# A change to a kernel

A Trainium2 kernel in raw Bass. Each change is traced through the code before it is run; then its result is given, and at the end why.

## The inputs

The reference program's inputs, by name, type and shape:

~~~text
x: float32 [64, 32, 512]
cond_128: float32 [64, 128]
fside_S_0: float32 [32]
L0_cond_W0: float32 [128, 128]
L0_cond_b0: float32 [128]
L0_cond_W1: float32 [128, 128]
L0_cond_b1: float32 [128]
L0_cond_W2: float32 [128, 8]
L0_cond_b2: float32 [8]
L0_cond_weight: float32 [8, 32, 32, 1]
L0_cond_bias_k: float32 [8, 32]
L0_attn_in_proj_w: float32 [10304, 512]
L0_attn_conv_weight: float32 [6144, 4]
L0_attn_conv_bias: float32 [6144]
L0_attn_dt_bias: float32 [64]
L0_attn_A_log: float32 [64]
L0_attn_D: float32 [64]
L0_attn_norm_weight: float32 [4096]
L0_attn_out_proj_w: float32 [512, 4096]
L0_cond2_weight: float32 [32, 8, 9]
L0_cond2_c_weight: float32 [32, 128]
L0_ffn_weight: float32 [512, 512]
L0_ffn_bias: float32 [512]
L0_ffn_centroids: float32 [64, 512]
L0_ffn_assignments: int32 [512]
~~~

## The kernel

This version passes the check below. Parts that the changes do not touch are left out, as marked.

~~~python
from contextlib import ExitStack
import concourse.bass as bass
from concourse import mybir
from concourse.alu_op_type import AluOpType as ALU
F32 = mybir.dt.float32
FR = mybir.dt.float32r
I32 = mybir.dt.int32
ACT = mybir.ActivationFunctionType
AX = mybir.AxisListType
NT = 16
NS = 32
XP = 520
RW = 3
RO = 2
C_ID, C_U, C_GM, C_WM, C_ONE, C_R, C_V, C_B4, C_T16, C_IOTA, C_END = 0, 128, 256, 384, 512, 640, 768, 800, 804, 820, 821
P_CW, P_CB, P_D, P_NW, P_B0, P_B1, P_DTB, P_AL, P_FS, P_END = 0, 192, 240, 272, 304, 305, 306, 307, 308, 309
ATANH = (0.3333333366025886, 0.19999853166420317, 0.14296178984803795, 0.10853288028800023, 0.11612164156967222)
GELU_IN = 128 + 128 + 64 + 8
class Queue:
    def __init__(self, book, step=1):
        self.items, self.book = [], book
    def wait(self, kind, key):
        self.items.append(("wait", kind, key))
    def op(self, fn, kind=None, key=None, step=1):
        if kind is not None:
            events = self.book.setdefault(kind, {})
            assert key not in events, (kind, key)
            events[key] = (len(events) + 1) * step
        self.items.append(("op", fn, kind, step))
    def emit(self, eng, sems):
        seen = {}
        for it in self.items:
            if it[0] == "wait":
                v = self.book[it[1]][it[2]]
                if seen.get(it[1], 0) < v:
                    eng.wait_ge(sems[it[1]], v)
                    seen[it[1]] = v
            else:
                ins = it[1](eng)
                if it[2] is not None:
                    ins.then_inc(sems[it[2]], it[3])
def adaln_attn_ffn_kernel(nc, x, emb, gin, b2, wbank, biask, w_in, w_dt, w_out, prm, cst, cw4, ctxw,
                          w_ffn, b_ffn, asg, x2s, out):
    ctx = ExitStack()
    with ctx:
        def sb(name, shape, dt=F32):
            return ctx.enter_context(nc.sbuf_tensor(name, shape, dt))
        acc = sb("acc", [128, NT, XP])
# ... lines 49 to 54 left out
        yh = sb("yh", [128, 2, 512], FR)
# ... lines 56 to 81 left out
        y = sb("y", [128, 2, 512])
        yq = sb("yq", [128, 512])
        yg = sb("yg", [128, 512])
        ysum = sb("ysum", [128, 256])
        yss = sb("yss", [128, 2, 128])
# ... lines 87 to 89 left out
        C = sb("C", [128, C_END])
        P = sb("P", [128, P_END])
        AW = sb("AW", [128, NT, 32])
        bd2 = sb("bd", [128, 2, 128])
        abh2 = sb("ab", [64, 2, 128], FR)
        sm = sb("sm", [64, 64])
        scol = sb("scol", [128, 1])
        gin_t = y[:, 0, 0:GELU_IN]
        w4 = sb("w4", [128, 3, 32])
        cxb = sb("cxb", [128, NT])
        s4 = sb("s4", [128, 8])
        pmx = sb("pmx", [128, 64])
        ex = sb("ex", [128, 2, 64])
        PS = ctx.enter_context(nc.psum_tensor("PS", [128, 8, 512], F32))
        PP, PT, PG, PY, PO = (0, 1, 4), 2, 3, (5, 6), (7, 7, 5, 6)
        SEG = (7, 6)
# ... lines 106 to 111 left out
        def bc(a, *shape):
            return a.to_broadcast(list(shape))
        sp.op(lambda e: e.dma_start(gin_t, gin), "ld_g", 0, 16)
        sp.op(lambda e: e.dma_start(P[:, :], prm), "ld_p", 0, 16)
# ... lines 116 to 121 left out
        for T in range(4):
            sp.op(lambda e, T=T: e.dma_start(acc[:, T, 4:516], x[T]), f"ld_x0{T}", 0, 16)
        early = RW
        for m in range(early):
            sp.op(lambda e, m=m: e.dma_start(rw[:, m, :], w_in[m]), f"ld_w{m}", (0, m), 16)
        sp.op(lambda e: e.dma_start(cb[:, 0, 0:256], w_dt), "ld_wd", 0, 16)
        sp.op(lambda e: e.dma_start(y[:, 1, 0:96], cw4), "ld_c4", 0, 16)
        sp.op(lambda e: e.dma_start(yq[:, 0:128], ctxw), "ld_cx", 0, 16)
        for c in range(1, 4):
            sp.op(lambda e, c=c: e.dma_start(acc[:, 4 * c:4 * c + 4, 4:516], x[4 * c:4 * c + 4].rearrange("t p d -> p t d")),
                  f"ld_x{c}", 0, 16)
        def load_w(u, m):
            q = 10 * u + m
            if q >= RW:
                qq = q - RW
                sp.wait("w_lo", (qq // 10, qq % 10))
                sp.wait("w_hi", (qq // 10, qq % 10))
            sp.op(lambda e: e.dma_start(rw[:, q % RW, :], w_in[(10 * (u % 8) + m)]), f"ld_w{q % RW}", (u, m), 16)
        def load_o(u, j):
            q = 4 * u + j
            if q >= RO:
                qq = q - RO
                sp.wait("o_lo", (qq // 4, qq % 4))
                sp.wait("o_hi", (qq // 4, qq % 4))
            sp.op(lambda e: e.dma_start(ro[:, q % RO, :], w_out[4 * (u % 8) + j]), f"ld_o{q % RO}", (u, j), 16)
        def split_w_hi(u, m):
            q = 10 * u + m
            act.wait(f"ld_w{q % RW}", (u, m))
            if u >= 1:
                act.wait("proj", (2 * u - 1, m))
            act.op(lambda e: e.copy(wh[:, m, :], rw[:, q % RW, :]), "w_hi", (u, m))
        def split_w_lo(u, m):
            q = 10 * u + m
            pool.wait("w_hi", (u, m))
            pool.op(lambda e: e.tensor_tensor(wl[:, m, :], rw[:, q % RW, :], f(wh[:, m, :]), ALU.subtract), "w_lo", (u, m))
        def split_o_hi(u, j):
            q, c = 4 * u + j, P_NW + 4 * (u % 8) + j
            act.wait(f"ld_o{q % RO}", (u, j))
            if u >= 1:
                act.wait("O", (2 * u - 1, 3))
            act.op(lambda e: e.mul(oh[:, j, :], ro[:, q % RO, :], P[:, c:c + 1]), "o_hi", (u, j))
        def split_o_lo(u, j):
            q, c = 4 * u + j, P_NW + 4 * (u % 8) + j
            dve.wait("o_hi", (u, j))
            dve.op(lambda e: e.scalar_tensor_tensor(out=ol[:, j, :], in0=ro[:, q % RO, :], scalar=P[:, c:c + 1],
                                                    in1=f(oh[:, j, :]), op0=ALU.mult, op1=ALU.subtract), "o_lo", (u, j))
        dve.op(lambda e: e.memset(mh[:, :], -0.5), "mh", 0)
        dve.op(lambda e: e.memset(Lt[:, 0:512], 1.0), "fill", 0)
        dve.wait("fill", 0)
        dve.op(lambda e: e.tensor_copy(yh[:, 0, :], Lt[:, 0:512]), "ones", 0)
        def keep_busy(times):
            pe.wait("ones", 0)
            for _ in range(times):
                pe.op(lambda e: e.matmul(PS[:, SEG[0], :], yh[:, 0, 0:128], yh[:, 0, :], start=True, stop=True))
        act.wait("mh", 0)
        act.op(lambda e: e.activation(s4[:, 7:8], mh[:, 0:1], ACT.Gelu), "table", 0)
        dve.op(lambda e: e.memset(acc[:, :, 0:4], 0.0), "pad", 0)
        dve.op(lambda e: e.memset(acc[:, :, 516:520], 0.0), "pad", 1)
        dve.wait("ld_c", 0)
        dve.op(lambda e: e.tensor_copy(onr, C[0:64, C_ONE:C_ONE + 128]), "uf", 0)
        dve.op(lambda e: e.tensor_copy(uf[:, :], C[:, C_U:C_U + 128]), "uf", 1)
        W0, W1, eT, W2 = gin_t[:, 0:128], gin_t[:, 128:256], gin_t[:, 256:320], gin_t[:, 320:328]
        h1, h2 = yg[:, 0:64], yg[:, 64:128]
        keep_busy(4)
        pe.wait("ld_g", 0)
        pe.op(lambda e: e.matmul(PS[:, PT, 0:64], W0, eT, start=True, stop=True), "mlp", 0)
        act.wait("mlp", 0)
        act.wait("ld_p", 0)
        act.op(lambda e: e.activation(h1, PS[:, PT, 0:64], ACT.Gelu, bias=P[:, P_B0:P_B0 + 1]), "mlpa", 0)
        keep_busy(1)
        pe.wait("mlpa", 0)
        pe.op(lambda e: e.matmul(PS[:, PG, 0:64], W1, h1, start=True, stop=True), "mlp", 1)
        act.wait("mlp", 1)
        act.op(lambda e: e.activation(h2, PS[:, PG, 0:64], ACT.Gelu, bias=P[:, P_B1:P_B1 + 1]), "mlpa", 1)
        keep_busy(1)
        pe.wait("mlpa", 1)
        pe.op(lambda e: e.matmul(PS[0:64, PT, 0:8], h2, W2, start=True, stop=True), "mlp", 2)
        dve.wait("mlp", 2)
        dve.wait("ld_b2", 0)
        lg, eb, att, nm1, sm1, rc1 = sm[:, 8:16], sm[:, 16:24], sm[:, 24:32], sm[:, 32:33], sm[:, 33:34], sm[:, 34:35]
        dve.op(lambda e: e.tensor_tensor(lg, PS[0:64, PT, 0:8], b2t, ALU.add), "sx", 0)
        dve.wait("sx", 0)
        dve.op(lambda e: e.tensor_reduce(nm1, lg, AX.X, ALU.max, negate=True), "sx", 1)
        act.wait("sx", 1)
        act.op(lambda e: e.activation(eb, lg, ACT.Exp, bias=nm1, accum_out=sm1), "sxe", 0)
        dve.wait("sxe", 0)
        dve.op(lambda e: e.reciprocal(rc1, sm1), "sx", 2)
        dve.wait("sx", 2)
        dve.op(lambda e: e.tensor_scalar(att, eb, rc1, None, ALU.mult), "sx", 3)
        dve.wait("sx", 3)
        attx = cb[0:64, 1, 0:128].rearrange("p (t k) -> p t k", t=16)
        dve.op(lambda e: e.tensor_tensor(attx, bc(att.rearrange("p (o k) -> p o k", o=1), 64, 16, 8),
                                         bc(C[0:64, C_T16:C_T16 + 16].rearrange("p (t o) -> p t o", o=1), 64, 16, 8),
                                         ALU.mult), "sx", 4)
        keep_busy(6)
        pe.wait("sx", 4)
        pe.wait("ld_bk", 0)
        pe.op(lambda e: e.matmul(PS[:, PY[0], 0:128], C[0:64, C_R:C_R + 128], cb[0:64, 1, 0:128], start=True, stop=True), "mix", 0)
        pe.op(lambda e: e.transpose(PS[0:8, PY[1], 0:64], att, C[0:64, C_ID:C_ID + 64]), "mix", 1)
        attr = big[:, 4096:4224].rearrange("p (t k) -> p t k", t=16)
        attT = pb[0:8, 64:128]
        dve.wait("mix", 0)
        dve.op(lambda e: e.tensor_copy(big[:, 4096:4224], PS[:, PY[0], 0:128]), "mx", 0)
        dve.wait("mix", 1)
        dve.op(lambda e: e.tensor_copy(attT, PS[0:8, PY[1], 0:64]), "mx", 1)
        keep_busy(1)
        pe.wait("mx", 1)
        pe.op(lambda e: e.matmul(PS[0:64, PG, 64:96], attT, bkt, start=True, stop=True), "mix", 2)
        def mixing_weights_pool(c):
            pool.wait("mx", 0)
            pool.wait("ld_wb", 0)
            tmp = big[:, 1024 * c:1024 * c + 1024].rearrange("p (t o k) -> p t o k", t=4, o=32)
            pool.op(lambda e: e.tensor_tensor(
                tmp, bc(attr[:, 4 * c:4 * c + 4, :].rearrange("p t (o k) -> p t o k", o=1), 128, 4, 32, 8),
                bc(wb.rearrange("p (u o) k -> p u o k", u=1), 128, 4, 32, 8), ALU.mult), "mxp", (c, 8))
            for k in (4, 2, 1):
                dst = tmp[:, :, :, 0:k] if k > 1 else AW[:, 4 * c:4 * c + 4, :].rearrange("p t (o k) -> p t o k", k=1)
                pool.wait("mxp", (c, 2 * k))
                pool.op(lambda e, k=k, dst=dst: e.tensor_tensor(dst, tmp[:, :, :, 0:k], tmp[:, :, :, k:2 * k], ALU.add),
                        "mxp", (c, k))
        def mixing_weights_part(T, c):
            n = c - T
            attp = PS[:, PY[0], 0:128].rearrange("p (t k) -> p t k", t=16)
            tmp = big[:, 256 * T:256 * c].rearrange("p (t o k) -> p t o k", t=n, o=32)
            dve.op(lambda e: e.tensor_tensor(
                tmp, bc(attp[:, T:c, :].rearrange("p t (o k) -> p t o k", o=1), 128, n, 32, 8),
                bc(wb.rearrange("p (u o) k -> p u o k", u=1), 128, n, 32, 8), ALU.mult), "mxt", T)
            dve.wait("mxt", T)
            dve.op(lambda e: e.tensor_reduce(AW[:, T:c, :], tmp, AX.X, ALU.add), "awt", T)
        def bias_split():
            dve.wait("mix", 2)
            dve.op(lambda e: e.tensor_copy(agbh, PS[0:64, PG, 64:96]), "mx", 2)
            dve.wait("mx", 2)
            dve.op(lambda e: e.tensor_tensor(agbl, PS[0:64, PG, 64:96], f(agbh), ALU.subtract), "mx", 3)
        def side_inputs():
            dve.wait("ld_c4", 0)
            dve.op(lambda e: e.tensor_tensor(w4[:, :, :].rearrange("p q o -> p (q o)"), y[:, 1, 0:96], C[:, C_WM:C_WM + 96],
                                             ALU.mult), "w4", 0)
            pe.wait("ld_cx", 0)
            pe.wait("mx", 0)
            pe.op(lambda e: e.matmul(PS[:, PY[0], 128:192], yq[:, 0:128], eT, start=True, stop=True), "cx", 0)
            cxt = yq[:, 128:192].rearrange("p (t b) -> p t b", b=4)
            dve.wait("cx", 0)
            dve.op(lambda e: e.tensor_tensor(cxt, PS[:, PY[0], 128:192].rearrange("p (t b) -> p t b", b=4),
                                             bc(C[:, C_B4:C_B4 + 4].rearrange("p (o b) -> p o b", o=1), 128, 16, 4), ALU.mult),
                   "cxm", 0)
            dve.wait("cxm", 0)
            dve.op(lambda e: e.tensor_reduce(yq[:, 192:208], cxt, AX.X, ALU.add), "cxm", 1)
            dve.wait("cxm", 1)
            dve.op(lambda e: e.tensor_scalar(cxb[:, :], yq[:, 192:208], P[:, P_FS:P_FS + 1], None, ALU.add), "cxm", 2)
        def dt_weights():
            act.wait("ld_wd", 0)
            act.op(lambda e: e.copy(wdh[:, :], cb[:, 0, 0:256]), "wd", 0)
            dve.wait("wd", 0)
            dve.op(lambda e: e.tensor_tensor(wdl[:, :], cb[:, 0, 0:256], f(wdh[:, :]), ALU.subtract), "wdl", 0)
        def decay_rates():
            dve.wait("ld_p", 0)
            dve.op(lambda e: e.tensor_scalar(s4[:, 0:1], P[:, P_AL:P_AL + 1], 80.0, None, ALU.min), "al", 0)
            act.wait("al", 0)
            act.op(lambda e: e.activation(s4[:, 1:2], s4[:, 0:1], ACT.Exp), "rate", 0)
            dve.wait("rate", 0)
            dve.op(lambda e: e.tensor_scalar(scol[:, :], s4[:, 1:2], -1.0, None, ALU.mult), "al", 1)
        def X_bank(T):
            return (PT, PO[0], PY[1], PP[2], PY[0], PO[0], PY[1], PY[0])[T] if T < 8 else PT
        def X_dve(T):
            bd = bd2[:, T % 2, :]
            if T >= 2:
                dve.wait("X", T - 2)
            dve.wait(*(("awt", min(T, 1)) if T < 4 else ("mxp", (T // 4, 1))))
            dve.op(lambda e: e.tensor_tensor(
                bd.rearrange("p (b o) -> p b o", b=4), bc(AW[:, T:T + 1, :], 128, 4, 32),
                bc(C[:, C_B4:C_B4 + 4].rearrange("p (b o) -> p b o", o=1), 128, 4, 32), ALU.mult), "bd", T)
            dve.wait("mx", 3)
            for b, src, kind in ((abh2, agbh, "ab"), (abl2, agbl, "abl")):
                dve.op(lambda e, b=b, src=src: e.tensor_tensor(
                    b[:, T % 2, :].rearrange("p (b o) -> p b o", b=4), bc(f(src).rearrange("p (u o) -> p u o", u=1), 64, 4, 32),
                    bc(C[0:64, C_ID + 4 * T:C_ID + 4 * T + 4].rearrange("p (b o) -> p b o", o=1), 64, 4, 32), ALU.mult), kind, T)
        def X_pe(T, free):
            bd, bank = bd2[:, T % 2, :], X_bank(T)
            pe.wait("uf", 0)
            pe.wait("bd", T)
            pe.wait("ab", T)
            pe.wait("abl", T)
            pe.wait(f"ld_x0{T}" if T < 4 else f"ld_x{T // 4}", 0)
            for w in free:
                pe.wait(*w)
            for b, first in ((abh2, True), (abl2, False)):
                pe.op(lambda e, b=b, first=first: e.matmul(PS[:, bank, :].rearrange("p (k t) -> p k t", k=4), onr,
                                                           bc(b[:, T % 2, :].rearrange("p (k t) -> p k t", k=1), 64, 4, 128),
                                                           start=first, stop=False))
            for k in range(4):
                fn = lambda e, k=k: e.matmul(PS[:, bank, 128 * k:128 * k + 128], acc[:, T, 4 + 128 * k:132 + 128 * k],
                                             bd, start=False, stop=(k == 3))
                pe.op(fn, "X", T) if k == 3 else pe.op(fn)
        def X_split(T, dst_h=None):
            a = 128 * (T % 8)
            src = PS[:, X_bank(T), :].rearrange("p (k t) -> p k t", k=4)
            act.wait("X", T)
            act.op(lambda e: e.copy(xh[:, :, a:a + 128], src), "xh", T)
            dve.wait("xh", T)
            dve.op(lambda e: e.tensor_tensor(xl[:, :, a:a + 128], src, f(xh[:, :, a:a + 128]), ALU.subtract), "xl", T)
        def D_bank(b):
            return PT if b == 0 else PY[0]
        def D_pe(b, free):
            a = 512 * (b % 2)
# ... lines 327 to 342 left out
            def step(fn):
                if count[0]:
                    dve.wait("dch", (b, count[0] - 1))
                dve.op(fn, "dch", (b, count[0]))
                count[0] += 1
# ... lines 348 to 362 left out
            def plus_max():
                dve.wait("dre", (b, 0))
                step(lambda e: e.scalar_tensor_tensor(out=dr[:, :], in0=dr[:, :], scalar=2.0, in1=d, op0=ALU.mult, op1=ALU.add))
            def last():
                dve.wait("al", 1)
                dve.wait("dch", (b, count[0] - 1))
                dve.op(lambda e: e.tensor_scalar(da[:, :], dr[:, :], scol[:, :], -120.0, ALU.mult, ALU.max), "dsp", b)
# ... lines 370 to 378 left out
        def DT_pe(b, free):
            pe.wait("dsp", b)
            for w in free:
                pe.wait(*w)
            for i, src in enumerate((dr[:, 0:128], dr[:, 128:256], da[:, 0:128], da[:, 128:256])):
                fn = lambda e, i=i, src=src: e.transpose(PS[:, SEG[0], 128 * i:128 * i + 128], src, ident)
                pe.op(fn, "DT", b) if i == 3 else pe.op(fn)
        def DT_split(b):
            a = 4 * (b % 2)
            turned = lambda t: t[:, a:a + 4, :].rearrange("p (r i) c -> p i r c", r=2)
            dt, av_ = (PS[:, SEG[0], k:k + 256].rearrange("p (i r c) -> p i r c", i=2, r=2) for k in (0, 256))
            act.wait("DT", b)
            act.op(lambda e: e.copy(turned(dtt), dt), "dtt", b)
            act.op(lambda e: e.copy(turned(ah), av_), "ah", b)
            dve.wait("ah", b)
            dve.op(lambda e: e.tensor_tensor(turned(al), av_, f(turned(ah)), ALU.subtract), "alo", b)
        shared = [("mx", 3)]
        def who(n):
            return n // 16, (n % 16) // 2, n % 2
# ... lines 398 to 419 left out
        def evac(n, m):
# ... lines 421 to 424 left out
            if m < 6:
# ... lines 426 to 429 left out
                if z == 0:
                    act.wait("mx", 1)
                    act.wait("wd", 0)
                    act.wait("mix", 2)
# ... lines 434 to 437 left out
            else:
                act.wait(*(("yg", (n - 1, 3)) if n >= 1 else ("mxp", (3, 1))))
                act.op(lambda e: e.activation(gate[:, m - 6, :], PS[:, bank, :], ACT.Silu), "ev", (n, m))
        def taps(n, m):
# ... lines 442 to 468 left out
        def xsd_op(n, j):
            half, g, tb = who(n)
            act.wait("silu", (n, 2 + j))
            act.wait(*(("y", (n - 1, 3)) if n >= 1 else ("mxp", (3, 1))))
            c = P_D + 4 * g + j
            act.op(lambda e: e.mul(xsd[:, j, :], xs[:, j, :], P[:, c:c + 1]), "xsd", (n, j))
# ... lines 475 to 487 left out
        def seg(n):
# ... lines 489 to 493 left out
            for r in range(2):
                if n >= 1:
                    pe.wait("acc", (n - 1, 1 + 2 * r))
                else:
                    pe.wait("xl", 5 + r)
# ... lines 499 to 501 left out
        def expo(n):
            for r in range(2):
                act.wait("seg", (n, r))
                if n >= 1:
                    act.wait("M", (n - 1, 3))
                act.op(lambda e, r=r: e.activation(Lt[:, 512 * r:512 * r + 512], PS[:, SEG[r], :], ACT.Exp), "L", (n, r))
# ... lines 508 to 539 left out
        def M_dve(n, i):
            r = i % 2
            if i >= 2 or n >= 1:
                dve.wait("Y", divmod(4 * n + i - 2, 4))
            dve.wait("L", (n, i // 2))
            dve.wait("Gm", (n, i))
            dve.op(lambda e: e.tensor_tensor(
                Mb[:, r], bc(Lt[:, 256 * i:256 * i + 256].rearrange("p (h o t) -> p h o t", h=8, o=1), 128, 8, 4, 32),
                bc(gmt[:, r, :].rearrange("p (o q t) -> p o q t", o=1, q=4), 128, 8, 4, 32), ALU.mult), "M", (n, i))
        def Y(n, i):
# ... lines 550 to 556 left out
            elif n >= 1:
                pe.wait("acc", (n - 1, 2))
            if i == 0 and n in block_at:
                pe.wait("dsp", block_at[n])
# ... lines 561 to 565 left out
        def y_dve(n, i):
# ... lines 567 to 570 left out
            if z == 0:
                dve.wait("cx", 0)
            if z == 1:
                dve.wait("w4", 0)
            if z >= 2:
                dve.wait("yq", divmod(z - 2, 4))
                dve.wait("yg", divmod(z - 2, 4))
            dve.op(lambda e: e.tensor_tensor(y[:, r, :].rearrange("p (j t) -> p j t", j=4),
                                             PS[:, PY[r], :].rearrange("p (j t) -> p j t", j=4),
# ... lines 580 to 583 left out
            if z >= 1:
                dve.wait("yl", divmod(z - 1, 4))
            dve.op(lambda e: e.tensor_tensor(yg[:, :].rearrange("p (j t) -> p j t", j=4),
                                             y[:, r, :].rearrange("p (j t) -> p j t", j=4),
                                             gate[:, :, a:a + 128], ALU.mult), "yg", (n, i))
        def y_act(n, i):
            z, r = 4 * n + i, i % 2
# ... lines 591 to 593 left out
            if z >= 1:
                act.wait("ys1", divmod(z - 1, 4))
            act.op(lambda e: e.activation(yq[:, :], y[:, r, :], ACT.Square), "yq", (n, i))
            act.wait("yg", (n, i))
            act.wait("seg", (n, 1))
            if z >= 2:
                act.wait("O", divmod(z - 2, 4))
            act.op(lambda e: e.copy(yh[:, r, :], yg[:, :]), "yh", (n, i))
        def y_pool(n, i):
            z, r = 4 * n + i, i % 2
            pool.wait("yq", (n, i))
            if z >= 1:
                pool.wait("ys2", divmod(z - 1, 4))
            pool.op(lambda e: e.tensor_tensor(ysum[:, :], yq[:, 0:256], yq[:, 256:512], ALU.add), "ys1", (n, i))
            pool.wait("ys1", (n, i))
            if z >= 2:
                pool.wait("S", divmod(z - 2, 4))
            pool.op(lambda e: e.tensor_tensor(yss[:, r, :], ysum[:, 0:128], ysum[:, 128:256], ALU.add), "ys2", (n, i))
            pool.wait("yh", (n, i))
            pool.op(lambda e: e.tensor_tensor(yl[:, r, :], yg[:, :], f(yh[:, r, :]), ALU.subtract), "yl", (n, i))
        def S(n, i):
            z, r = 4 * n + i, i % 2
            pe.wait("ys2", (n, i))
            pe.wait(*shared[0])
            shared[0] = ("var", (n, i))
            pe.op(lambda e: e.matmul(PS[:, PG, 256 + 128 * r:384 + 128 * r], yss[:, r, :], C[:, C_ONE:C_ONE + 128],
                                     start=True, stop=True), "S", (n, i))
        def rstd_dve(n, i):
            z, r = 4 * n + i, i % 2
            dve.wait("S", (n, i))
            if z >= 4:
                dve.wait("rs", divmod(z - 4, 4))
            dve.op(lambda e: e.tensor_scalar(vr[:, i:i + 1], PS[:, PG, 256 + 128 * r:257 + 128 * r], 1.0 / 512.0, 1e-5,
                                             ALU.mult, ALU.add), "var", (n, i))
        def rstd_pool(n, i):
            z = 4 * n + i
            pool.wait("var", (n, i))
            pool.wait("mh", 0)
            if z >= 4:
                pool.wait("acc", divmod(z - 4, 4))
            pool.op(lambda e: e.tensor_tensor(rs[:, i:i + 1], vr[:, i:i + 1], mh[:, 0:1], ALU.pow), "rs", (n, i))
        def O(n, i):
            z, r, u = 4 * n + i, i % 2, n // 2
            pe.wait("yh", (n, i))
            pe.wait("yl", (n, i))
            pe.wait("o_lo", (u, 3))
            if i == 0:
                pe.wait("L", (n, 0))
            elif i == 1:
                pe.wait("acc", (n, 0))
            else:
                pe.wait("y", (n, i))
# ... lines 646 to 648 left out
            q = 0
            for j in range(4):
                for v, w in ((yh, oh), (yh, ol), (yl, oh)):
                    fn = lambda e, j=j, v=v, w=w, q=q: e.matmul(PS[:, PO[i], :], v[:, r, 128 * j:128 * j + 128], w[:, j, :],
                                                                start=(q == 0), stop=(q == 11))
                    pe.op(fn, "O", (n, i)) if q == 11 else pe.op(fn)
                    q += 1
        def add_out(n, i):
            half, g, tb = who(n)
            T, r = 8 * half + 4 * tb + i, i % 2
            dve.wait("O", (n, i))
            dve.wait("rs", (n, i))
            dve.wait("X", T)
            if n >= 2 and g >= 1:
                dve.wait("acc", (n - 2, i))
            dve.op(lambda e: e.scalar_tensor_tensor(out=acc[:, T, 4:516], in0=PS[:, PO[i], :], scalar=rs[:, i:i + 1],
                                                    in1=acc[:, T, 4:516], op0=ALU.mult, op1=ALU.add), "acc", (n, i))
        dve.wait("ld_wb", 0)
        dve.wait("mx", 0)
        mixing_weights_part(0, 1)
        bias_split()
        X_dve(0)
        mixing_weights_part(1, 4)
        keep_busy(6)
        for T in range(4):
            if T < 3:
                X_dve(T + 1)
            X_pe(T, [("mx", 1)] if T else [("sx", 0)])
            X_split(T)
            split_w_hi(0, T)
            split_w_lo(0, T)
        mixing_weights_pool(1)
        dt_weights()
        decay_rates()
        side_inputs()
        pace0 = (0, 7, 6, 0, 0, 0, 0, 7, 6, 0)
        pace = (0, 0, 0, 0, 0, 0, 0, 7, 6, 0)
        block_at = {0: 1, 15: 2, 16: 3}
        def X_tile(T, n):
            free = [{4: ("cxm", 0), 5: ("xl", 1), 6: ("xl", 2), 7: ("xl", 4)}.get(T, ("xl", T - 1))]
            if n >= 1:
                free.append(("dtx", (n - 1, 3)))
            X_pe(T, free)
            X_split(T)
        def stage(n):
            real, prev = n < NS, n >= 1
            b = block_at.get(n)
            chain = D_chain(0) if n == 0 else []
            for m in range(10 if real else 7):
                lag = 1
                if b is not None and 0 <= m - lag <= 3:
                    X_dve(4 * b + m - lag)
                if prev:
                    when = dict(O=(1, 3, 4, 5), rstd=(2, 4, 5, 6), acc=(2, 4, 5, 6)) if real else dict(O=(1, 2, 3, 4), rstd=(2, 3, 4, 5),
                                                                                                   acc=(2, 3, 4, 5))
                    at = lambda kind: [i for i in range(4) if when[kind][i] == m]
                    for i in at("rstd"):
# ... lines 706 to 711 left out
                    if m <= 1:
                        A_dve(n - 1, m + 2)
                        M_dve(n - 1, m + 2)
                    for i in at("acc"):
                        add_out(n - 1, i)
                if real:
# ... lines 718 to 732 left out
                if real:
# ... lines 734 to 737 left out
                    if n == 0 and m < 6:
                        split_w_hi(0, m + 4)
                        split_w_lo(0, m + 4)
                    if m < 6:
# ... lines 742 to 753 left out
                    if n % 2 == 1 and n < NS - 1:
                        split_w_hi(n // 2 + 1, m)
                        split_w_lo(n // 2 + 1, m)
                if n == 0 and m in (2, 3):
# ... lines 758 to 761 left out
                if b is not None:
                    if 1 <= m - lag <= 4:
                        X_tile(4 * b + m - 1 - lag, n)
                    if m == 6:
                        D_pe(b, [("acc", (n - 1, 2))] if n >= 1 else [("xl", 7)])
                        chain.extend(D_chain(b))
                if prev:
# ... lines 769 to 788 left out
                if n == NS:
# ... lines 790 to 793 left out
                    if m >= 2:
                        second(m - 2)
        end_n = NS - 1
        def last_acc(T):
            return ("acc", (16 * (T // 8) + 14 + (T // 4) % 2, T % 4))
        def store_x2(T):
            sp.wait(*last_acc(T))
            sp.wait("pad", 1)
            sp.op(lambda e: e.dma_start(x2s[T], acc[:, T, :]), f"sx{T // 4}", T, 16)
        def G_of(T):
            w = (wh, wl)[(T % 4) // 2][:, :, :].rearrange("p a b -> p (a b)").bitcast(F32)
            return w[:, 2068 * (T % 2):2068 * (T % 2) + 2068].rearrange("p (b c) -> p b c", b=4)
        def load_G(T):
            sp.wait(f"sx{T // 4}", 4 * (T // 4) + 3)
            if T < 4:
                sp.wait("proj", (end_n, 4 if T % 2 == 0 else 8))
            else:
                sp.wait("cv", T - 4)
            for j in range(4):
                src = bass.AP(x2s.tensor, T * 128 * XP + j, [[XP, 32], [32 * XP, 4], [1, 517]])
                sp.op(lambda e, j=j, src=src: e.dma_start(G_of(T)[32 * j:32 * j + 32], src), f"ld_G{T % 4}", (T, j), 16)
        xhf = xh[:, :, :].rearrange("p a b -> p (a b)")
        xlf = xl[:, :, :].rearrange("p a b -> p (a b)")
        fh = xhf[:, 0:2304].rearrange("p (k c) -> p k c", k=4)
        fl = xlf[:, 0:2304].rearrange("p (k c) -> p k c", k=4)
        rwf = rw[:, :, :].rearrange("p a b -> p (a b)")
        rof = ro[:, :, :].rearrange("p a b -> p (a b)")
        raws = (rwf[:, 0:576], rwf[:, 576:1152], rof[:, 0:576], rwf[:, 0:576])
        bB = pb[:, :]
        asi, asf, ohf = xs[0:64, 2, :].bitcast(I32), xs[0:64, 3, :], Lt[0:64, 0:512]
        LATE = 10
        def x3_slot(high, T):
            if T < LATE:
                return (xhf if high else xlf)[:, 2304 + 512 * (T % 3):2816 + 512 * (T % 3)]
            if T < LATE + 4:
                return (oh if high else ol)[:, T - LATE, :]
            return (yh if high else yl)[:, T - LATE - 4, :]
        for u in range(16):
            if u == 0:
                for m in range(early, 10):
                    load_w(0, m)
            for j in range(4):
                load_o(u, j)
            if u < 15:
                for m in range(10):
                    load_w(u + 1, m)
            if u == 8:
                for T in range(8):
                    store_x2(T)
        sp.wait("w_lo", (15, 9))
        for k in (0, 1):
            sp.op(lambda e, k=k: e.dma_start(raws[k], w_ffn[k]), f"ld_f{k}", 0, 16)
        sp.wait("o_lo", (15, 3))
        sp.op(lambda e: e.dma_start(raws[2], w_ffn[2]), "ld_f2", 0, 16)
        load_G(0)
# ... lines 849 to 852 left out
        sp.op(lambda e: e.dma_start(raws[3], w_ffn[3]), "ld_f3", 0, 16)
        sp.wait("silu", (end_n, 5))
        sp.op(lambda e: e.dma_start(bB, b_ffn), "ld_bf", 0, 16)
        sp.wait("T", (end_n, 3))
        for j in range(4):
            sp.wait("xsd", (end_n, j))
        sp.op(lambda e: e.dma_start(asi, asg), "ld_as", 0, 16)
        for T in range(8, 12):
            store_x2(T)
        def weights2(k):
            act.wait(f"ld_f{k}", 0)
            act.wait("proj", (end_n, 9))
            act.op(lambda e: e.copy(fh[:, k, :], raws[k]), "fh", k)
            pool.wait("fh", k)
            pool.op(lambda e: e.tensor_tensor(fl[:, k, :], raws[k], f(fh[:, k, :]), ALU.subtract), "fl", k)
        def one_hot():
            dve.wait("ld_as", 0)
            dve.op(lambda e: e.tensor_copy(asf, asi), "oh0", 0)
            dve.wait("oh0", 0)
            dve.wait("M", (end_n, 3))
            dve.op(lambda e: e.tensor_scalar(ohf, asf, C[0:64, C_IOTA:C_IOTA + 1], None, ALU.is_equal), "oh1", 0)
            dve.op(lambda e: e.memset(pmx[:, :], 0.0), "pm", -1)
        spots = [big[:, 2048 + 512 * T:2560 + 512 * T] for T in range(14)] + [dtx[:, 0, :], dtx[:, 1, :]]
        qs = sb("qs", [128, NT])
        def conv2(T):
            bank = PP[T % 2]
            pe.wait(f"ld_G{T % 4}", (T, 3))
            if T >= 2:
                pe.wait("x3", T - 2)
            else:
                pe.wait("ev", (end_n, 8 + T))
            G = G_of(T)
            for q, off in enumerate((0, 4, 5)):
# ... lines 886 to 889 left out
        def x3_act(T):
            act.wait("cv", T)
            if T >= 2:
                act.wait("xt", T - 2)
            else:
                act.wait("T", (end_n, 3))
            act.op(lambda e: e.activation(xs[:, T % 2, :], PS[:, PP[T % 2], :], ACT.Identity, bias=cxb[:, T:T + 1]), "x3", T)
        def turn(T):
            pe.wait("x3", T)
            if T >= 1:
                pe.wait("x3l", T - 1)
            else:
                pe.wait("dtx", (end_n, 3))
            for k in range(4):
                fn = lambda e, k=k: e.transpose(PS[:, PT, 128 * k:128 * k + 128], xs[:, T % 2, 128 * k:128 * k + 128], ident)
                pe.op(fn, "xt", T) if k == 3 else pe.op(fn)
        def x3_split(T):
            act.wait("xt", T)
            if T >= LATE:
                act.wait("O", (end_n, 3))
            elif T >= 3:
                act.wait("ff", (T - 3, 0))
            act.op(lambda e: e.copy(x3_slot(True, T), PS[:, PT, :]), "x3h", T)
            dve.wait("x3h", T)
            dve.op(lambda e: e.tensor_tensor(x3_slot(False, T), PS[:, PT, :], f(x3_slot(True, T)), ALU.subtract), "x3l", T)
        FB = ((SEG[0], PP[2]), PY)
        def ffn_bank(T, c):
            if c == 0 and T >= LATE + 2:
                return (PP[0], PP[1], FB[0][1], FB[1][1])[T - LATE - 2]
            return FB[T % 2][c]
        def ffn(T, c):
            bank = ffn_bank(T, c)
            pe.wait("x3l", T)
            pe.wait("fl", 3)
            if c == 0 and T >= LATE + 4:
                pe.wait("dn", (T, 1))
            elif c == 0 and T >= LATE + 2:
                pe.wait("x3", T + 2)
            elif T >= 2:
                pe.wait("dn", (T - 2, c))
            else:
                pe.wait("acc", (end_n, 1) if T == 0 else (end_n, 3))
            q = 0
            for k in range(4):
                for v, w in ((True, fh), (True, fl), (False, fh)):
                    fn = lambda e, k=k, v=v, w=w, q=q: e.matmul(
                        PS[:, bank, 0:288], x3_slot(v, T)[:, 128 * k:128 * k + 128],
                        w[:, k, 288 * c:288 * c + 288], start=(q == 0), stop=(q == 11))
                    pe.op(fn, "ff", (T, c)) if q == 11 else pe.op(fn)
                    q += 1
        def dense(T, c):
            a, b = ((0, 288), (288, 512))[c]
            dve.wait("ff", (T, c))
            if T == 0:
                dve.wait("yh", (end_n, 3))
                dve.wait("Y", (end_n, 3))
            if c == 1:
                dve.wait("se", T)
            dve.op(lambda e: e.tensor_tensor(spots[T][:, a:b], PS[:, ffn_bank(T, c), 0:b - a], bB[:, a:b], ALU.add), "dn", (T, c))
        def ffn_ops(T):
            r = T % 2
            banks = FB[r]
            lgt = PS[:, banks[1], 224:288]
            nm, sx, rc = s4[:, 2 + r:3 + r], s4[:, 4 + r:5 + r], s4[:, 6 + r:7 + r]
            d = spots[T]
            dve.wait("ff", (T, 1))
            if T >= 1:
                dve.wait("fn", T - 1)
                dve.wait("q", T - 1)
            dve.op(lambda e: e.tensor_reduce(s4[:, 0:1], lgt, AX.X, ALU.max), "fm", T)
            dve.wait("fm", T)
            dve.op(lambda e: e.tensor_scalar(nm, s4[:, 0:1], -10.0, None, ALU.mult), "fn", T)
            act.wait("fn", T)
            if T >= 2:
                act.wait("pm", T - 2)
                act.wait("qm", T - 2)
            act.op(lambda e: e.activation(ex[:, r, :], lgt, ACT.Exp, bias=nm, scale=10.0, accum_out=sx), "se", T)
            dve.wait("ld_bf", 0)
            if T < LATE:
                dense(T, 0)
            dense(T, 1)
            dve.op(lambda e: e.reciprocal(rc, sx), "frc", T)
            dve.wait("frc", T)
            dve.op(lambda e: e.tensor_scalar(ex[:, r, :], ex[:, r, :], rc, None, ALU.mult), "pp", T)
            dve.wait("pp", T)
            dve.wait("pm", T - 1)
            dve.op(lambda e: e.tensor_tensor(pmx[:, :], pmx[:, :], ex[:, r, :], ALU.max), "pm", T)
            dve.op(lambda e: e.tensor_reduce(s4[:, 1:2], ex[:, r, :], AX.X, ALU.max), "qm", T)
            dve.wait("qm", T)
            dve.op(lambda e: e.tensor_scalar(qs[:, T:T + 1], s4[:, 1:2], 0.01, None, ALU.is_gt), "q", T)
            dve.wait("q", T)
            if T >= LATE:
                return
            dve.op(lambda e: e.scalar_tensor_tensor(out=d, in0=d, scalar=qs[:, T:T + 1], in1=acc[:, T, 4:516],
                                                    op0=ALU.mult, op1=ALU.add), "res", T)
        def second(step):
            if step < NT:
                conv2(step)
                x3_act(step)
            if 1 <= step <= NT:
                turn(step - 1)
                x3_split(step - 1)
            if 2 <= step <= NT + 1:
                ffn(step - 2, 1)
                if step - 2 < LATE:
                    ffn(step - 2, 0)
                ffn_ops(step - 2)
            if step == 5:
                for T in range(12, 16):
                    store_x2(T)
            if step + 4 < NT:
                load_G(step + 4)
        for n in range(NS + 1):
            stage(n)
        for step in range(5, NT + 2):
            second(step)
        for T in range(LATE, LATE + 2):
            ffn(T, 0)
        pe.wait("pm", NT - 1)
        pe.wait("x3l", NT - 1)
        pe.op(lambda e: e.transpose(PS[0:64, PT, 0:128], pmx[:, :], ident), "pt", 0)
        dve.wait("pt", 0)
        csel = gmt[0:64, 0, 0:128]
        dve.op(lambda e: e.tensor_reduce(sm[:, 40:41], PS[0:64, PT, 0:128], AX.X, ALU.max), "cs", 0)
        dve.wait("cs", 0)
        dve.op(lambda e: e.tensor_scalar(csel, bc(sm[:, 40:41], 64, 128), 0.01, None, ALU.is_gt), "cs", 1)
        ffn(LATE + 2, 0)
        pe.wait("cs", 1)
        pe.wait("oh1", 0)
        pe.wait("var", (end_n, 3))
        pe.op(lambda e: e.matmul(PS[:, PG, :], csel, ohf, start=True, stop=True), "rsel", 0)
        for T in range(LATE + 3, NT):
            ffn(T, 0)
        rsel = PS[:, PG, :]
        last_store = [0]
        def stored(T, kind):
            last_store[0] = T
            sp.wait(kind, T)
            sp.op(lambda e: e.dma_start(out[T], acc[:, T, 4:516]), "st", T, 16)
        def finish(T):
            dve.wait("rsel", 0)
            dve.wait("res", T)
            dve.wait(f"sx{T // 4}", 4 * (T // 4) + 3)
            dve.op(lambda e: e.copy_predicated(acc[:, T, 4:516], rsel.bitcast(I32), spots[T]), "fin", T)
            stored(T, "fin")
        def finish_late(T):
            d = spots[T]
            dense(T, 0)
            dve.wait("rsel", 0)
            dve.wait("dn", (T, 0))
            dve.op(lambda e: e.scalar_tensor_tensor(out=d, in0=d, scalar=qs[:, T:T + 1], in1=rsel, op0=ALU.mult, op1=ALU.mult), "sel", T)
            pool.wait("sel", T)
            pool.wait(f"sx{T // 4}", 4 * (T // 4) + 3)
            pool.op(lambda e: e.tensor_tensor(acc[:, T, 4:516], acc[:, T, 4:516], d, ALU.add), "add", T)
            stored(T, "add")
        for T in range(4):
            finish(T)
        for T in range(LATE, NT):
            finish_late(T)
            finish(T - LATE + 4)
        sp.wait("st", last_store[0])
        sems = {k: ctx.enter_context(nc.semaphore("s_" + k)) for k in book}
        block = ctx.enter_context(nc.Block())
        block.sync(lambda e: sp.emit(e, sems))
        block.tensor(lambda e: pe.emit(e, sems))
        block.scalar(lambda e: act.emit(e, sems))
        block.vector(lambda e: dve.emit(e, sems))
        block.gpsimd(lambda e: pool.emit(e, sems))
def kernel(x, cond_128, fside_S_0, L0_cond_W0, L0_cond_b0, L0_cond_W1, L0_cond_b1, L0_cond_W2, L0_cond_b2,
           L0_cond_weight, L0_cond_bias_k, L0_attn_in_proj_w, L0_attn_conv_weight, L0_attn_conv_bias, L0_attn_dt_bias,
           L0_attn_A_log, L0_attn_D, L0_attn_norm_weight, L0_attn_out_proj_w, L0_cond2_weight, L0_cond2_c_weight,
           L0_ffn_weight, L0_ffn_bias, L0_ffn_centroids, L0_ffn_assignments):
    import numpy as np
    import concourse.bacc as bacc
    from concourse.bass_utils import run_bass_kernel_spmd
    A = np.asarray
    cat = np.concatenate
    xa = A(x).reshape(16, 128, 512)
    embT = A(cond_128).T
    gin = cat([A(L0_cond_W0), A(L0_cond_W1), embT, A(L0_cond_W2)], axis=1)
    b2 = np.tile(A(L0_cond_b2)[None, :], (64, 1))
    wbank = np.tile(A(L0_cond_weight)[..., 0].transpose(2, 1, 0).reshape(32, 256), (4, 1))
    wi = A(L0_attn_in_proj_w)
    def lay(rows):
        return wi[rows].T.reshape(4, 128, 128).transpose(1, 0, 2).reshape(128, 512)
    rows = []
    for g in range(8):
        rows += [8192 + 128 * g, 9216 + 128 * g] + [4096 + 512 * g + 128 * j for j in range(4)] + [512 * g + 128 * j for j in range(4)]
    w_in = np.stack([lay(slice(r, r + 128)) for r in rows])
    w_dt = wi[10240:10304].T.reshape(4, 128, 64).transpose(1, 0, 2).reshape(128, 256)
    w_out = A(L0_attn_out_proj_w).T.reshape(32, 128, 512)
# ... lines 1081 to 1088 left out
    dtb = np.tile(A(L0_attn_dt_bias), 2)[:, None]
    alog = np.tile(A(L0_attn_A_log), 2)[:, None]
    prm = cat([cwp, cbp, Dp, nw, A(L0_cond_b0)[:, None], A(L0_cond_b1)[:, None], dtb, alog, np.tile(A(fside_S_0), 4)[:, None]], axis=1)
# ... lines 1092 to 1109 left out
    wt = np.tile(w2.transpose(1, 2, 0), (4, 1, 1))
    cw4 = np.concatenate([np.stack([wt[:, j], wt[:, 4 + j], wt[:, 8]], axis=1) for j in range(4)]).reshape(128, 96)
    ctxw = np.tile(A(L0_cond2_c_weight).T, (1, 4))
    w_ffn = cat([A(L0_ffn_weight).T, A(L0_ffn_centroids).T], axis=1).reshape(4, 128, 576)
    b_ffn = np.tile(cat([A(L0_ffn_bias), np.zeros(64, np.float32)])[None, :], (128, 1))
    asg = np.tile(A(L0_ffn_assignments)[None, :], (64, 1))
# ... lines 1116 to 1119 left out
    for name, a in arrays.items():
        a = np.ascontiguousarray(a)
        maps[f"in_{name}"] = a
        args.append(nc.dram_tensor(f"in_{name}", a.shape, mybir.dt.from_np(a.dtype), kind="ExternalInput").ap())
    o = nc.dram_tensor("out_x", (16, 128, 512), F32, kind="ExternalOutput").ap()
    x2s = nc.dram_tensor("x2s", (16, 128, XP), F32, kind="Internal").ap()
    adaln_attn_ffn_kernel(nc, *args, x2s, o)
    r = run_bass_kernel_spmd(nc, [maps], core_ids=[0])
    return r.results[0]["out_x"].reshape(64, 32, 512)
~~~

## The check

Each version is built for the chip and then run in the instruction-level simulator with its race detector on. The run must end, and the outputs must be finite and agree with the reference within bounds. A version can fail by a data race, a semaphore race, a deadlock, NaN or inf, wrong values, a read of memory that it has not written, or a refusal by the build. The simulator fills memory that was never written with NaN and refuses most reads of bytes that still belong to an earlier tile.

## Change 1, to the kernel above

~~~diff
--- before.py
+++ after.py
@@ -172,7 +172,7 @@
         def keep_busy(times):
             pe.wait("ones", 0)
             for _ in range(times):
-                pe.op(lambda e: e.matmul(PS[:, SEG[0], :], yh[:, 0, 0:128], yh[:, 0, :], start=True, stop=True))
+                pe.op(lambda e: e.matmul(PS[:, PP[0], :], yh[:, 0, 0:128], yh[:, 0, :], start=True, stop=True))
         act.wait("mh", 0)
         act.op(lambda e: e.activation(s4[:, 7:8], mh[:, 0:1], ACT.Gelu), "table", 0)
         dve.op(lambda e: e.memset(acc[:, :, 0:4], 0.0), "pad", 0)
@@ -253,13 +253,14 @@
             dve.op(lambda e: e.tensor_copy(agbh, PS[0:64, PG, 64:96]), "mx", 2)
             dve.wait("mx", 2)
             dve.op(lambda e: e.tensor_tensor(agbl, PS[0:64, PG, 64:96], f(agbh), ALU.subtract), "mx", 3)
+        def context_pe():
+            pe.wait("ld_cx", 0)
+            pe.wait("mx", 0)
+            pe.op(lambda e: e.matmul(PS[:, PY[0], 128:192], yq[:, 0:128], eT, start=True, stop=True), "cx", 0)
         def side_inputs():
             dve.wait("ld_c4", 0)
             dve.op(lambda e: e.tensor_tensor(w4[:, :, :].rearrange("p q o -> p (q o)"), y[:, 1, 0:96], C[:, C_WM:C_WM + 96],
                                              ALU.mult), "w4", 0)
-            pe.wait("ld_cx", 0)
-            pe.wait("mx", 0)
-            pe.op(lambda e: e.matmul(PS[:, PY[0], 128:192], yq[:, 0:128], eT, start=True, stop=True), "cx", 0)
             cxt = yq[:, 128:192].rearrange("p (t b) -> p t b", b=4)
             dve.wait("cx", 0)
             dve.op(lambda e: e.tensor_tensor(cxt, PS[:, PY[0], 128:192].rearrange("p (t b) -> p t b", b=4),
@@ -670,12 +671,23 @@
         X_dve(0)
         mixing_weights_part(1, 4)
         keep_busy(6)
+        X_dve(1)
         for T in range(4):
-            if T < 3:
-                X_dve(T + 1)
             X_pe(T, [("mx", 1)] if T else [("sx", 0)])
-            X_split(T)
-            split_w_hi(0, T)
+            keep_busy((4, 1, 1, 0)[T])
+            if T == 0:
+                X_split(0)
+                X_dve(2)
+                split_w_hi(0, 0)
+            if T == 1:
+                X_dve(3)
+            if T >= 1:
+                X_split(T)
+                split_w_hi(0, T)
+        context_pe()
+        keep_busy(4)
+        pool.wait("bd", 3)
+        for T in range(4):
             split_w_lo(0, T)
         mixing_weights_pool(1)
         dt_weights()
@@ -821,7 +833,7 @@
         raws = (rwf[:, 0:576], rwf[:, 576:1152], rof[:, 0:576], rwf[:, 0:576])
         bB = pb[:, :]
         asi, asf, ohf = xs[0:64, 2, :].bitcast(I32), xs[0:64, 3, :], Lt[0:64, 0:512]
-        LATE = 10
+        LATE, APART = 10, 2
         def x3_slot(high, T):
             if T < LATE:
                 return (xhf if high else xlf)[:, 2304 + 512 * (T % 3):2816 + 512 * (T % 3)]
@@ -980,6 +992,9 @@
             dve.wait("q", T)
             if T >= LATE:
                 return
+            if T < APART:
+                dve.op(lambda e: e.tensor_scalar(d, d, qs[:, T:T + 1], None, ALU.mult), "res", T)
+                return
             dve.op(lambda e: e.scalar_tensor_tensor(out=d, in0=d, scalar=qs[:, T:T + 1], in1=acc[:, T, 4:516],
                                                     op0=ALU.mult, op1=ALU.add), "res", T)
         def second(step):
@@ -1003,8 +1018,7 @@
             stage(n)
         for step in range(5, NT + 2):
             second(step)
-        for T in range(LATE, LATE + 2):
-            ffn(T, 0)
+        ffn(LATE, 0)
         pe.wait("pm", NT - 1)
         pe.wait("x3l", NT - 1)
         pe.op(lambda e: e.transpose(PS[0:64, PT, 0:128], pmx[:, :], ident), "pt", 0)
@@ -1013,12 +1027,11 @@
         dve.op(lambda e: e.tensor_reduce(sm[:, 40:41], PS[0:64, PT, 0:128], AX.X, ALU.max), "cs", 0)
         dve.wait("cs", 0)
         dve.op(lambda e: e.tensor_scalar(csel, bc(sm[:, 40:41], 64, 128), 0.01, None, ALU.is_gt), "cs", 1)
-        ffn(LATE + 2, 0)
         pe.wait("cs", 1)
         pe.wait("oh1", 0)
         pe.wait("var", (end_n, 3))
         pe.op(lambda e: e.matmul(PS[:, PG, :], csel, ohf, start=True, stop=True), "rsel", 0)
-        for T in range(LATE + 3, NT):
+        for T in range(LATE + 1, NT):
             ffn(T, 0)
         rsel = PS[:, PG, :]
         last_store = [0]
@@ -1042,11 +1055,29 @@
             pool.wait(f"sx{T // 4}", 4 * (T // 4) + 3)
             pool.op(lambda e: e.tensor_tensor(acc[:, T, 4:516], acc[:, T, 4:516], d, ALU.add), "add", T)
             stored(T, "add")
-        for T in range(4):
-            finish(T)
+        def finish_apart(T):
+            d = spots[T]
+            pool.wait("rows", 0)
+            pool.wait("res", T)
+            pool.wait(f"sx{T // 4}", 4 * (T // 4) + 3)
+            pool.op(lambda e: e.tensor_tensor(d, d, rows, ALU.mult), "sel2", T)
+            pool.wait("sel2", T)
+            pool.op(lambda e: e.tensor_tensor(acc[:, T, 4:516], acc[:, T, 4:516], d, ALU.add), "add", T)
+            stored(T, "add")
+        rows = y[:, 0, :]
+        act.wait("rsel", 0)
+        act.wait("yg", (end_n, 3))
+        act.op(lambda e: e.copy(rows, rsel), "rows", 0)
+        finish(2)
+        finish(3)
+        finish_apart(0)
+        finish(4)
+        finish(5)
+        finish_apart(1)
         for T in range(LATE, NT):
             finish_late(T)
-            finish(T - LATE + 4)
+            if T < LATE + 4:
+                finish(T - LATE + 6)
         sp.wait("st", last_store[0])
         sems = {k: ctx.enter_context(nc.semaphore("s_" + k)) for k in book}
         block = ctx.enter_context(nc.Block())
~~~

### Trace

1. The diff, hunk by hunk.
- `keep_busy` moves from bank `SEG[0]`=7 to `PP[0]`=0.
- The "cx" matmul into `PS[:, PY[0], 128:192]` (bank 5) moves into `context_pe` with its waits "ld_cx", ("mx",0).
- The prologue is reordered: `X_dve`, `X_split`, more `keep_busy`, `context_pe()`, `pool.wait("bd", 3)`, `split_w_lo` after the loop.
- `APART = 2`; for T<2 "res" becomes `d * qs` without `acc`.
- `ffn(T, 0)` for T=11, 12 moves behind the "rsel" matmul.
- New `finish_apart` on GpSimd, new ScalarE copy "rows" from bank `PG`=3 into `y[:, 0, :]`, new finish order.

2. Bank 0 under `keep_busy`. All calls lie in the prologue, before `stage(0)`. `X_bank` for T=0..3 gives 2, 7, 6, 4; the prologue's other printed users take banks 2, 3, 5, 6. No printed ScalarE or VectorE access touches bank 0 there. The next matmuls into `PP[0]` are in `proj`, left out; the Trainium skill, "PSUM — Partial Sum Buffer", states that matmuls start and complete in program order, so the fillers finish first. Bank 7 is now free of fillers while `X_split(1)` reads it.

3. Prologue queues, for deadlock. VectorE: `X_dve(0)`, part(1,4), `X_dve(1)`, xl0, `X_dve(2)`, `X_dve(3)`, xl1, xl2, xl3. TensorE: X0, X1, X2, X3, cx. ScalarE: xh0, w_hi0, xh1, w_hi1, xh2, w_hi2, xh3, w_hi3.
- `X_dve(2)` waits ("X",0), `X_dve(3)` waits ("X",1); X1 needs bd1, ab1, abl1, issued earlier. Slots T%2 are guarded by `dve.wait("X", T - 2)`.
- X3 needs bd3, which follows X1. No cycle.
- `split_w_hi(0, 3)` waits `ld_w0` key (0,3). `load_w(0, 3)` has q=3, qq=0, and waits ("w_lo",(0,0)) and ("w_hi",(0,0)). GpSimd's w_lo(0,0) now stands behind ("bd",3), which needs X1, not w_hi3. The chain resolves: bd3, w_lo0, load into `rw[:, 0]`, w_hi3, w_lo3.

4. The "cx" matmul. Position on TensorE: after X3, as before, since `side_inputs()` followed the loop. Is bank 5 still being read by `mixing_weights_part` ("mxt")? X3 waits ("bd",3), incremented on VectorE after `dve.wait("mxt", T)` for both parts, so those reads are complete. Its reader keeps `dve.wait("cx", 0)`. Both removed waits travel with the matmul.

5. `ffn_ops` for T<2: `d = d * qs`. The earlier waits in that function are unchanged. `dense(T, 0)` and `dense(T, 1)` wrote `d` on VectorE, and waits on later VectorE events ("frc", "pp", "q") stand between, as for the old instruction at this position; "q" T is incremented after both dense writes in the FIFO queue. The "res" counter still has keys 0..9 in order. Arithmetic: old result `rsel ? d*qs + acc : acc`; new `acc + (d*qs)*rows`. `rsel` is `csel` (0/1) times a one-hot, hence 0 or 1, so the values agree.

6. Moved `ffn` calls. TensorE order: ffn(10,0), pt, rsel, ffn(11..15,0). `ffn_bank(T,0)`: T=10 bank 7, 11 bank 4, 12 bank 0, 13 bank 1, 14 bank 4, 15 bank 6. Does ffn(14,0) overwrite bank 4 before dense(11,0) reads it? `FB = ((7, 4), (5, 6))`, so `FB[T % 2][0]` for T=11 is 5, not 4. Corrected: banks 7, 5, 0, 1, 4, 6, all distinct. Waits: T=11 ("dn",(9,0)); T=12, 13 ("x3",14), ("x3",15); T=14, 15 ("dn",(T,1)). Bank 5 is c=0 only; its last earlier use was T=9. All those events come from `second`, ahead of "cs" on their queues, so no cycle forms.

7. Finish coverage. `finish` for 2, 3, 4, 5, then T−LATE+6 = 6..9 for T=10..13; `finish_apart` 0, 1; `finish_late` 10..15. Sixteen stores, each once. Last store T=15, `sp.wait("st", 15)` = 16×16 = 256, the full count. "add" keys in GpSimd order: 0, 1, 10..15, no duplicate.

8. `finish_apart` on GpSimd. Operands `spots[T]`, `rows`, `acc` are all SBUF, legal. `rows` is written by the ScalarE copy and waited with ("rows",0). `d` is ordered by ("res",T); `acc` against `store_x2` by "sx0" key 3 = 64; ("sel2",T) orders the two GpSimd instructions. For T<2 VectorE no longer reads `acc[:, T]` in "res". Clean.

9. The write to `y[:, 0, :]`. Last writers and readers: `y_dve` and "yg" (31,2) on VectorE, r=0, covered by `act.wait("yg", (end_n, 3))`. ScalarE's own "yq" (31,2) read: GpSimd's "ys1" waits on it, and `act.wait("ys1", divmod(z - 1, 4))` for z=127 brings that back to ScalarE. Ordered.

10. The read of bank 3 by "rows". ScalarE: `act.wait("rsel", 0)`, `act.wait("yg", ...)`, then `e.copy(rows, rsel)`, reading `PS[:, 3, :]`, 128 partitions × 512 fp32, the whole bank. The "yg" wait was met long before, and ScalarE's previous work ("se" 15) precedes "pm" 15, which precedes pt and rsel. The copy is therefore released by the "rsel" increment.
VectorE after "cs" 1: `finish(2)` does `dve.wait("rsel", 0)`, `dve.wait("res", 2)`, `dve.wait("sx0", 3)`, then `copy_predicated(acc[:, 2, 4:516], rsel.bitcast(I32), spots[2])`, also reading all of bank 3. "res" 2 and "sx0" were met earlier. Does anything order this against "rows"? The only wait on "rows" is `pool.wait("rows", 0)`. No printed VectorE wait in `finish(2..5)` names an event downstream of it: "res" is VectorE's own, "sx" belongs to the stores of `x2s`. `finish_late` waits "ff", "rsel", "dn", none behind "rows". ScalarE waits on no "fin". Both engines are released by the same increment, s_rsel ≥ 1, and read the same bank on all four quadrants.
The Trainium skill, "PSUM — Partial Sum Buffer", states that two engines on one bank × quadrant at once raise `PSUM_COLLISION`, a ScalarE read against a VectorE read included, with wrong data for the readers. Before the change every printed reader of `rsel` was VectorE. This pair is unordered on every schedule: a PSUM bank conflict.

11. Remaining places. New semaphores "rows" and "sel2" add two kinds. No new tensor. `stage`, `proj`, `D_chain` lines are left out and unchanged.

12. Weighing. Steps 3 to 9 close on printed waits, step 2 on program order and left-out `proj` lines; no deadlock, no unwritten read, and the arithmetic is equivalent. The one fault is step 10: the ScalarE copy "rows" and VectorE's `finish(2)` and its successors read bank 3 with no ordering, starting from the same event. The uncertainty is whether the detector reports a read against a read; the check counts bank conflicts as data races. Forecast: a data race in the tail, on bank 3.

Verdict before the run: it fails with a data race (chance of passing: 17 in 100).

### Result

The version failed with a data race.

~~~text
PsumBankConflict: PSUM bank conflict (core 0): DVE READ(PS) and the earlier Activation READ(PS) both use PSUM bank 3, partitions 0-31, and nothing orders them: the earlier instruction is Activation instruction #1287 and engine DVE is only synchronized with Activation instructions through #1286.
Prior Instruction I-14285 : ACT TensorCopy wait:S[s_rsel]>=1 out=[dt.float32@y_set:[[1024, 128], [1, 512]]] in=[dt.float32@PS_set+1536:[[4096, 128], [1, 512]]]  update:S[s_rows]++1
Current Instruction I-19039 : DVE CopyPredicated wait:S[s_sx0]>=64 out=[dt.float32@acc_set+1044:[[8320, 128], [1, 512]]] in=[dt.int32@PS_set+1536:[[4096, 128], [1, 512]], dt.float32@big_set+3072:[[9216, 128], [1, 512]]]  update:S[s_fin]++1
~~~

## Why change 1 failed

Another version passed the same check. Against the failing version:

~~~diff
--- before.py
+++ after.py
@@ -1065,9 +1065,10 @@
             pool.op(lambda e: e.tensor_tensor(acc[:, T, 4:516], acc[:, T, 4:516], d, ALU.add), "add", T)
             stored(T, "add")
         rows = y[:, 0, :]
-        act.wait("rsel", 0)
+        pe.op(lambda e: e.matmul(PS[:, PT, :], csel, ohf, start=True, stop=True), "rsel2", 0)
+        act.wait("rsel2", 0)
         act.wait("yg", (end_n, 3))
-        act.op(lambda e: e.copy(rows, rsel), "rows", 0)
+        act.op(lambda e: e.copy(rows, PS[:, PT, :]), "rows", 0)
         finish(2)
         finish(3)
         finish_apart(0)
~~~

The new line `act.op(lambda e: e.copy(rows, rsel), "rows", 0)` reads all of `PS[:, PG, :]`, bank 3, after `act.wait("rsel", 0)`. `finish(2)` reads the same bank on VectorE through `rsel.bitcast(I32)`, after waits on "rsel", "res" and "sx0". The only wait on "rows" is `pool.wait("rows", 0)`, so nothing holds VectorE behind the copy.

The message names this pair. I-14285 reads `PS_set+1536` = 3×512 and writes `y_set`. I-19039 writes `acc_set+1044` = 2×520+4 from `big_set+3072` = 2048+2×512, tile 2.

The rule is in the message and in the Trainium skill, "PSUM — Partial Sum Buffer": two engines on one bank and quadrant at once collide, reads against reads included, and the readers mostly get wrong data. A chip would be harmed whenever the two reads overlap (not run). In the passing kernel `finish` was safe because VectorE alone read `rsel`.

The repair repeats the matmul into `PS[:, PT, :]`, bank 2, as "rsel2" and points ScalarE's wait and copy there. This cures the fault: bank 2's earlier VectorE read ("cs" 0) is ordered by `pe.wait("cs", 1)`, and bank 3 keeps one reading engine.

The trace in hindsight. The forecast was right. Step 10 decided it by pairing the "rows" copy with `finish(2)` on bank 3, the very pair the message reports. Step 6 first gave bank 4 for T=11 and corrected it to 5 on the spot; banks 7, 5, 0, 1, 4, 6 recount correctly. Step 2 rested on left-out `proj` lines and said so. The result settles the doubt of step 12: the detector does report a read against a read. No second fault was named, and the passing version differs only in this copy and its matmul.

To carry over. When a change adds a ScalarE read of a PSUM bank that VectorE also reads, check for a wait between those two readers or a separate bank; both waiting on the producing matmul does not order them.
